# A change to a kernel

A Trainium2 kernel in raw Bass. Each change is traced through the code before it is run; then its result is given, and at the end why.

## The inputs

From the reference program:

~~~python
kernel_name = 'mk_audio_tower_d1_tok_audfeat1024_r4_6f4d16'
~~~

The reference program's inputs, by name, type and shape:

~~~text
x: float32 [8, 750, 256]
L0_tok_conv_w: float32 [256, 256, 2]
L0_tok_conv_b: float32 [256]
L0_tok_ln_gamma: float32 [256]
L0_tok_ln_beta: float32 [256]
L0_attn_Wq: float32 [1024, 256]
L0_attn_Wk: float32 [256, 256]
L0_attn_Wv: float32 [256, 256]
L0_attn_Wo: float32 [256, 1024]
L0_ffn_wg1: float32 [256, 64]
L0_ffn_bg1: float32 [64]
L0_ffn_wg2: float32 [64, 8]
L0_ffn_w_in: float32 [8, 256, 512]
L0_ffn_w_out: float32 [8, 512, 256]
~~~

## The kernel

This version passes the check below. Parts that the changes do not touch are left out, as marked.

~~~python
import concourse.bass as bass
from concourse import mybir
from contextlib import ExitStack
F32 = mybir.dt.float32
F32R = mybir.dt.float32r
I32 = mybir.dt.int32
U32 = mybir.dt.uint32
ALU = mybir.AluOpType
ACT = mybir.ActivationFunctionType
AX = mybir.AxisListType
BATCHES, FRAMES, DM = 8, 750, 256
SEQ = FRAMES // 2
P = 128
TT = -(-SEQ // P)
LAST = SEQ - (TT - 1) * P
QW = SEQ + SEQ % 2
TOK = BATCHES * SEQ
HEADS, KV, HD = 16, 4, 64
PAIRS = HEADS // 2
# ... lines 20 to 23 left out
EXPERTS, HID, TOPK, GATE = 8, 512, 2, 64
CAP = TOK + P
ROW = DM + 2
FT = (TOK * TOPK + EXPERTS * (P - 1)) // P
NOWHERE = EXPERTS * CAP
# ... lines 29 to 35 stand in the diff
assert REG == 2 * W1 and REG <= 512
LAG = 2
NP_ = 4
LATE_PAIRS = {1: PAIRS - 2, 4: PAIRS - 1}
LOWER, UPPER = slice(0, 64), slice(64, 128)
NR = 4
# ... lines 42 to 47 stand in the diff
WO = ["w0", "w1", "w2"]
XT = ["xt0", "xt1", "xt2"]
CV = ["cv0", "cv1", "cv2"]
X2T = ["x2t0", "x2t1"]
XNT = ["xnt0", "xnt1"]
RK = ["tri", "tot"]
def jobs_of(back, front, attention=True):
# ... lines 55 to 67 left out
class Turn:
    def __init__(self, b):
        self.b = b
        self.attention = not (isinstance(b, int) and b in (-1, BATCHES))
# ... lines 72 to 80 left out
            names, self.base = jobs_of(True, self.front), b * PER_TURN
        start = 0 if not isinstance(self.base, int) else self.base % 3
# ... lines 83 to 88 stand in the diff
    def upto(self, name):
        return self.base + (self.local[name] - FIRST_JOB + 1)
# ... lines 91 to 104 left out
def sent(b):
    return b * (16 * TOPK * TT)
class Link:
    def __init__(self, sem, engine):
        self.sem, self.engine, self.n = sem, engine, 0
# ... lines 110 to 113 left out
def build(nc, x, conv_w, conv_b, gamma, beta, wq, wk, wv, wo, wg1, bg1, wg2, w_in, w_out, xs, ys, rs_dram, out):
    ctx = ExitStack()
    with ctx:
        def sem(name):
            return ctx.enter_context(nc.semaphore(name))
        def sb(stack, name, shape, dt=F32):
            return stack.enter_context(nc.sbuf_tensor(name, shape, dt))
        keep = ctx
# ... lines 122 to 127 left out
        wg2_sb = sb(keep, "wg2_sb", [GATE, EXPERTS])
# ... lines 129 to 134 stand in the diff
        rstd3 = sb(keep, "rstd3", [P, TT])
# ... lines 136 to 152 left out
        carry = sb(keep, "carry", [P, TT + 1, EXPERTS])
        carry0 = sb(keep, "carry0", [P, EXPERTS])
# ... lines 155 to 160 left out
        place = sb(keep, "place", [P, TT, TOPK])
        padi = sb(keep, "padi", [1, EXPERTS], I32)
        cntf = sb(keep, "cntf", [P, EXPERTS])
# ... lines 164 to 169 stand in the diff
        tile_j = sb(keep, "tile_j", [1, FT])
        total1 = sb(keep, "total1", [1, 1])
        over = sb(keep, "over", [1, FT, EXPERTS])
        overw = sb(keep, "overw", [1, FT, EXPERTS])
        expf = sb(keep, "expf", [1, FT])
        rowf = sb(keep, "rowf", [1, FT])
        rowg = sb(keep, "rowg", [1, FT])
        past = sb(keep, "past", [1, FT])
        rowh = sb(keep, "rowh", [1, FT])
        table = sb(keep, "table", [1, 2, FT], I32)
        pad_rows = sb(keep, "pad_rows", [P, ROW])
        tick_dve = sb(keep, "tick_dve", [1, 1])
# ... lines 182 to 187 stand in the diff
        gamma_b = sb(early, "gamma_b", [P, DM])
        beta_b = sb(early, "beta_b", [P, DM])
        xth = sb(early, "xth", [P, TT, 2 * DM], F32R)
# ... lines 191 to 231 stand in the diff
        act_h = sb(late, "act_h", [P, 2, HID])
# ... lines 233 to 240 stand in the diff
        S_BANK, O_BANK, G_BANK = 0, 3, 5
# ... lines 242 to 249 left out
        filled = sem("filled")
        drained = sem("drained")
# ... lines 252 to 256 left out
        pv_done = sem("pv_done")
# ... lines 258 to 262 left out
        normed = sem("normed")
# ... lines 264 to 267 left out
        h1_ready = sem("h1_ready")
# ... lines 269 to 277 left out
        scattered = sem("scattered")
        dve_link = sem("dve_link")
        pool_link = sem("pool_link")
        pad_ready = sem("pad_ready")
# ... lines 282 to 288 stand in the diff
        fx_filled = sem("fx_filled")
# ... lines 290 to 297 left out
        fy_done = sem("fy_done")
# ... lines 299 to 301 left out
        fin_ready = sem("fin_ready")
# ... lines 303 to 313 stand in the diff
        @block.sync
        def _(sp):
            def load_x(b):
# ... lines 317 to 319 left out
                sp.dma_start(x_sb[0:LAST, TT - 1, :],
                             x[bass.ds(b, 1), (TT - 1) * P:SEQ, :].rearrange("a p f -> p (a f)")).then_inc(x_in, 16)
# ... lines 322 to 327 left out
            for i, w in enumerate((wk, wv)):
                at = ST_KV + i * 2 * KV * HD
# ... lines 330 to 342 left out
            def spread_sums(n, slot):
# ... lines 344 to 346 left out
                sp.dma_start(sums[SR:2 * SR, slot, :], ring[0:1, slot, 1, :]).then_inc(sums_in[slot], 16)
            def spread_recip(n, slot):
                sp.wait_ge(rsums_ready, n + 1)
                sp.dma_start(rs_dram[slot, :, :].rearrange("s (r c) -> (s r) c", r=SR),
                             rsums[:, slot, :]).then_inc(rsums_out, 16)
                sp.wait_ge(rsums_out, (n + 1) * 16)
# ... lines 353 to 358 stand in the diff
                    if p == 0 and not (isinstance(b, int) and b == 0):
                        spread_recip(n - 1, (p - 1) % NR)
                    spread_sums(n, p % NR)
                    if p > 0:
# ... lines 363 to 405 stand in the diff
            for b in range(BATCHES):
                sp.dma_start(fin_in[:, b, 0:TT - 1, :],
                             ys[b * SEQ:b * SEQ + (TT - 1) * P, :].rearrange("(t p) f -> p t f", p=P)
                             ).then_inc(fin_loaded[b], 16)
                sp.dma_start(fin_in[0:LAST, b, TT - 1, :],
                             ys[b * SEQ + (TT - 1) * P:(b + 1) * SEQ, :]).then_inc(fin_loaded[b], 16)
        @block.gpsimd
        def _(pool):
            g = nc.gpsimd
            link = Link(pool_link, pool)
            def tick(before):
                pool.wait_ge(ticked, before + 1)
                g.tensor_tensor(tick_pool[:, :], eps_c[0:1, 0:1], eps_c[0:1, 0:1], ALU.add).then_inc(ticked, 1)
# ... lines 419 to 473 left out
            def front_affine(b):
# ... lines 475 to 477 left out
                g.tensor_tensor(h_batch(b), xsum[:, :, :],
                                beta_b[:, :].unsqueeze(1).to_broadcast([P, TT, DM]),
                                ALU.add).then_inc(h1_ready, 1)
            def front(b):
# ... lines 482 to 491 stand in the diff
                            out=xs, out_offset=bass.IndirectOffsetOnAxis(ap=slot[:, t, k:k + 1], axis=0),
                            in_=payload[:, k, t, :], in_offset=None,
                            bounds_check=EXPERTS * CAP - 1, oob_is_err=False).then_inc(scattered, 16)
            def divide(n, p):
                slot = p % NR
                pool.wait_ge(recip_in[slot], recip_uses(n, p) * 32)
                for half in range(2):
                    rows = slice(64 * half, 64 * half + 64)
# ... lines 500 to 511 left out
            def turn(tn):
# ... lines 513 to 542 left out
            turn(Turn(BATCHES - 1))
# ... lines 544 to 561 stand in the diff
            F = ACT.Copy
            for src, dst in ((conv_b, bias2), (gamma, gamma_b), (beta, beta_b)):
                act.dma_start(dst[:, :], src.partition_broadcast(P)).then_inc(consts_in, 16)
# ... lines 565 to 592 left out
            def turn(tn):
# ... lines 594 to 606 left out
                for p in range(PAIRS):
# ... lines 608 to 627 left out
                    if p == 4 and tn.back:
                        copy_rows(b - 1)
                    if p == 5 and tn.back:
# ... lines 631 to 636 stand in the diff
            def gate(tn):
                act.wait_ge(filled, tn.upto("g"))
                s.activation(gate_t[:, :], general(tn, "g", TT * P)[0:GATE, :], ACT.Gelu,
                             bias=bg1_sb[:, 0:1]).then_inc(gate_ready, 1)
# ... lines 641 to 661 stand in the diff
            def gelu(n, u):
                act.wait_ge(fh_filled, n + 1)
                s.activation(act_h[:, u % 2, :], ps[:, 2 + u % 2, :], ACT.Gelu).then_inc(gelued, 1)
            def ft_high(n, u):
                for half, cols in enumerate(HALVES):
                    act.wait_ge(ft_filled, n * 2 + (half + 1))
                    s.activation(fhh[:, u % 2, cols], ps[:, 4 + half, 0:HID // 2], F).then_inc(ft_hi, 1)
# ... lines 669 to 674 stand in the diff
                    if more or u + 2 < UNROLL:
                        fx_high(j + 2, u + 2)
# ... lines 677 to 683 stand in the diff
                act.wait_ge(fin_ready, b + 1)
# ... lines 685 to 690 left out
        def _(dve):
            v = nc.vector
            link = Link(dve_link, dve)
            def tick():
                return v.memset(tick_dve[:, :], 0.0)
# ... lines 696 to 741 left out
            def residual(tn, b):
                for t in range(TT):
                    dve.wait_ge(filled, tn.upto(WO[t]))
                    v.tensor_tensor(h_tile(b, t), general(tn, WO[t], DM), h_tile(b, t), ALU.add
                                    ).then_inc(drained, 1)
                dve.wait_ge(drained, tn.upto(WO[TT - 1]))
                moments(lambda t: h_tile(b, t), mv3, 2, stats3)
            def back_xn(b):
                if not isinstance(b, int) or b > 0:
                    dve.wait_ge(scattered, sent(b))
                norm(lambda t: payload[:, 0, t, 0:DM], lambda t: h_tile(b, t), mv3, rstd3, 2, b + 1, xn2_ready)
            def x2t_copy(tn):
                for c in range(2):
                    dve.wait_ge(filled, tn.upto(X2T[c]))
                    v.tensor_copy(x2t[:, c, :], general(tn, X2T[c], TT * P)).then_inc(drained, 1)
            def shift(tn, b):
                dve.wait_ge(filled, tn.upto("l"))
                src = general(tn, "l", TT * EXPERTS).rearrange("p (t e) -> p t e", t=TT)
                link(v.tensor_reduce(mx[:, :, :], src, AX.X, ALU.max))
                v.tensor_tensor(shifted[:, :, :], src, mx[:, :, :].to_broadcast([P, TT, EXPERTS]),
                                ALU.subtract).then_inc(shift_ready, 1)
                dve.wait_ge(shift_ready, b + 1)
                tick().then_inc(drained, 2)
            def choose(b):
# ... lines 766 to 790 left out
            def slots(tn, b):
                dve.wait_ge(filled, tn.upto("tot"))
                tot = general(tn, "tot", TT * EXPERTS).rearrange("p (t e) -> p t e", t=TT)
                tri = general(tn, "tri", TT * EXPERTS).rearrange("p (t e) -> p t e", t=TT)
                for t in range(TT):
                    link(v.tensor_tensor(carry[:, t + 1, :], carry[:, t, :], tot[:, t, :], ALU.add))
                link(v.tensor_tensor(rank[:, :, :], carry[:, 0:TT, :], tri, ALU.add))
                tick().then_inc(drained, 2)
                v.tensor_tensor(pick0[:, :, :], hot0[:, :, :], rank[:, :, :], ALU.mult)
                v.tensor_copy(carry[:, 0, :], carry[:, TT, :])
                link(v.tensor_tensor(pick1[:, :, :], hot1[:, :, :], rank[:, :, :], ALU.mult))
                v.tensor_reduce(slotf[:, :, 0:1], pick0[:, :, :], AX.X, ALU.add)
                link(v.tensor_reduce(slotf[:, :, 1:2], pick1[:, :, :], AX.X, ALU.add))
                link(v.tensor_tensor(slotg[:, :, :], slotf[:, :, :], beyond[:, :, :], ALU.add))
                v.tensor_copy(slot[:, :, :], slotg[:, :, :]).then_inc(slots_ready, 1)
# ... lines 806 to 874 left out
            def turn(tn):
                b = tn.b
                qk_low(tn)
                for p in range(PAIRS):
# ... lines 879 to 897 left out
                        front_norm(b + 1)
# ... lines 899 to 904 stand in the diff
                        if tn.back:
# ... lines 906 to 908 left out
                    if p == 5 and tn.back:
                        shift(tn, b - 1)
                        choose(b - 1)
                    if p == 6 and tn.front:
# ... lines 913 to 975 stand in the diff
                                ALU.subtract).then_inc(fx_lo, 1)
            def ft_low(n, u):
                for half, cols in enumerate(HALVES):
                    dve.wait_ge(ft_hi, n * 2 + (half + 1))
                    v.tensor_tensor(fhl[:, u % 2, cols], ps[:, 4 + half, 0:HID // 2], fhh[:, u % 2, cols].bitcast(F32),
                                    ALU.subtract).then_inc(ft_lo, 1)
            def gated(n, u, reuse):
# ... lines 983 to 993 stand in the diff
                    gated(j, u, None if head and u < 3 else i * 32 + (16 * (u // 3)))
# ... lines 995 to 1001 stand in the diff
            dve.wait_ge(fin_clear, 1)
            for b in range(BATCHES):
# ... lines 1004 to 1006 left out
                v.tensor_tensor(o, o, h_batch(b), ALU.add).then_inc(fin_ready, 1)
        @block.tensor
        def _(pe):
# ... lines 1010 to 1015 stand in the diff
                    pe.wait_ge(drained, n - 2)
# ... lines 1017 to 1021 left out
            def transposes(tn):
                for t in range(TT):
                    claim(tn, XT[t])
                    dst = general(tn, XT[t])
# ... lines 1026 to 1069 left out
            def score(n, j):
                if not isinstance(n, int) or n >= 1:
                    pe.wait_ge(capped, n)
                for half in range(2):
                    g = 2 * (j // 4) + half
                    region = ps[:, S_BANK + half, :]
                    for kt, dst in ((0, region[:, 0:W0]), (2, region[:, W0:REG]),
                                    (1, ps[:, S_BANK + 2, half * W1:(half + 1) * W1])):
                        cols = slice(kt * P, (kt + 1) * P)
# ... lines 1079 to 1081 left out
            def values(n, p):
                pe.wait_ge(masked, n + 1)
                buf = prob[:, p % NP_, :]
                for half in range(2):
# ... lines 1086 to 1088 left out
                    dst = ps[:, O_BANK + half, :]
# ... lines 1090 to 1093 left out
                    t_.matmul(dst[:, 2 * P:QW], vo[0:LAST, 2, g, :], r[0:LAST, W0:REG],
                              start=False, stop=True).then_inc(pv_done, 1)
            def output(tn, b):
                pe.wait_ge(normed, (b + 1) * PAIRS)
                for t in range(TT):
                    claim(tn, WO[t])
                    rows = P if t < TT - 1 else QW - t * P
                    for c in range(PAIRS):
# ... lines 1102 to 1107 stand in the diff
                    claim(tn, X2T[c])
                    dst = general(tn, X2T[c], TT * P)
                    for t in range(TT):
                        last = t_.transpose(dst[:, t * P:(t + 1) * P], payload[:, 0, t, c * P:(c + 1) * P],
                                            ident[:, :])
                    last.then_inc(filled, 1)
            def router_hidden(tn, b):
                claim(tn, "g")
                pe.wait_ge(drained, tn.upto(X2T[1]))
                for c in range(2):
                    last = t_.matmul(general(tn, "g", TT * P)[0:GATE, :], wg1_sb[:, c, :], x2t[:, c, :],
                                     start=(c == 0), stop=(c == 1))
                last.then_inc(filled, 1)
            def router_logits(tn, b):
                claim(tn, "l")
                pe.wait_ge(gate_ready, b + 1)
                for t in range(TT):
                    last = t_.matmul(general(tn, "l")[:, t * EXPERTS:(t + 1) * EXPERTS],
                                     gate_t[:, t * P:(t + 1) * P], wg2_sb[:, :], start=True, stop=True)
                last.then_inc(filled, 1)
            def counts(tn, b):
                pe.wait_ge(chosen_ready, b + 1)
                for name, m in (("tri", before_m), ("tot", ones_m)):
                    claim(tn, name)
                    t_.matmul(general(tn, name, TT * EXPERTS), m[:, :],
                              chosen[:, :, :].rearrange("p t e -> p (t e)"), start=True, stop=True
                              ).then_inc(filled, 1)
# ... lines 1135 to 1177 left out
            turns(pe.Fori, turn)
# ... lines 1179 to 1189 stand in the diff
                    pe.wait_ge(fx_lo, n - 1)
# ... lines 1191 to 1194 left out
            def up(n, u, e):
                pe.wait_ge(fx_lo, n + 1)
                if not isinstance(n, int) or n >= 2:
# ... lines 1198 to 1204 stand in the diff
                for half in range(2):
                    if not isinstance(n, int) or n >= 1:
                        pe.wait_ge(ft_lo, n * 2 + (half - 1))
                    for c in (2 * half, 2 * half + 1):
                        last = t_.transpose(ps[:, 4 + half, c % 2 * P:(c % 2 + 1) * P],
# ... lines 1210 to 1235 stand in the diff
                        up(j + 1, u + 1, after)
                    if more or u + 2 < UNROLL:
                        row_transposes(j + 2, u + 2, i if u + 2 < UNROLL else i + 1)
                    down(j, u, e)
                    e = after
            pe.wait_ge(table_ready, 1)
# ... lines 1242 to 1249 stand in the diff
def kernel(x, L0_tok_conv_w, L0_tok_conv_b, L0_tok_ln_gamma, L0_tok_ln_beta, L0_attn_Wq, L0_attn_Wk, L0_attn_Wv,
# ... lines 1251 to 1277 left out
    xs = nc.dram_tensor("expert_rows", (NOWHERE + P, ROW), F32).ap()
# ... lines 1279 to 1284 left out
~~~

## The check

Each version is built for the chip and then run in the instruction-level simulator with its race detector on. The run must end, and the outputs must be finite and agree with the reference within bounds. A version can fail by a data race, a semaphore race, a deadlock, NaN or inf, wrong values, a read of memory that it has not written, or a refusal by the build. The simulator fills memory that was never written with NaN and refuses most reads of bytes that still belong to an earlier tile.

## Change 1, to the kernel above

~~~diff
--- before.py
+++ after.py
@@ -29,7 +29,13 @@
 OFF = 1 << 20
 UNROLL = 6
 HALVES = (slice(0, HID // 2), slice(HID // 2, HID))
-EARLY_EXPERTS = 4
+LISTED = BATCHES - 2
+FIRST = 24
+REST = FT - FIRST
+EW = 4 * 2 * HID
+DURING = 4
+assert FIRST % UNROLL == 0 and FIRST > 2 * UNROLL
+assert P * FIRST + EXPERTS * (P - 1) <= LISTED * SEQ * TOPK
 assert FT % UNROLL == 0 and TT == 3 and SEQ <= WINDOW + P
 W0, W1, W2 = QW, QW - P, QW - 2 * P
 REG = W0 + W2
@@ -42,6 +48,9 @@
 SR = 8
 SW = QW // SR
 assert QW % SR == 0
+AT_TRANSPOSES, AT_HIDDEN, AT_LOGITS, AT_SLOTS = 2, 3, 4, 6
+SPLITS = [(e, half) for e in range(EXPERTS) for half in range(2)]
+SPLIT_FROM = 4
 EARLY_Q = 6
 QKV = ["k0", "k1"] + [f"q{j}" for j in range(EARLY_Q)] + ["v0", "v1", "v2"]
 LATE_QS = [f"q{j}" for j in range(EARLY_Q, PAIRS)]
@@ -83,6 +92,8 @@
         self.local = {name: k for k, name in enumerate(names)}
         self.bank_start = start
     def bank(self, name):
+        if not self.attention and self.b == BATCHES and name not in WO:
+            return 2
         return (self.bank_start + self.local[name]) % 3
     def before(self, name):
         return self.base + (self.local[name] - FIRST_JOB)
@@ -129,6 +140,13 @@
         ident = sb(keep, "ident", [P, P])
         before_m = sb(keep, "before_m", [P, P])
         ones_m = sb(keep, "ones_m", [P, P])
+        stats = sb(keep, "stats", [P, TT, 6])
+        mv1 = sb(keep, "mv1", [P, TT, 2])
+        ve1 = sb(keep, "ve1", [P, TT])
+        rstd1 = sb(keep, "rstd1", [P, TT])
+        mv2 = sb(keep, "mv2", [P, TT, 2])
+        ve2 = sb(keep, "ve2", [P, TT])
+        rstd2 = sb(keep, "rstd2", [P, TT])
         stats3 = sb(keep, "stats3", [P, TT, 6])
         mv3 = sb(keep, "mv3", [P, TT, 2])
         ve3 = sb(keep, "ve3", [P, TT])
@@ -164,6 +182,9 @@
         cnti = sb(keep, "cnti", [P, EXPERTS], I32)
         cnts = sb(keep, "cnts", [P, EXPERTS], I32)
         tilesf = sb(keep, "tilesf", [P, EXPERTS])
+        starts = sb(keep, "starts", [P, EXPERTS])
+        done = sb(keep, "done", [P, EXPERTS])
+        onward = sb(keep, "onward", [P, EXPERTS])
         ends = sb(keep, "ends", [P, EXPERTS])
         lag_rows = sb(keep, "lag_rows", [P, EXPERTS])
         iota_j = sb(keep, "iota_j", [1, FT])
@@ -182,6 +203,10 @@
         tick_pool = sb(keep, "tick_pool", [1, 1])
         eps_c = sb(keep, "eps_c", [P, TT])
         early = ExitStack()
+        qs = sb(early, "qs", [P, 2, PAIRS, QW], F32R)
+        kh = sb(early, "kh", [P, KV, TT * P], F32R)
+        kl = sb(early, "kl", [P, KV, TT * P], F32R)
+        scores_bytes = 4 * (2 * PAIRS * QW + 2 * KV * TT * P)
         x_sb = sb(early, "x_sb", [P, TT, 2 * DM])
         xsum = sb(early, "xsum", [P, TT, DM])
         bias2 = sb(early, "bias2", [P, DM])
@@ -191,41 +216,26 @@
         xtl = sb(early, "xtl", [P, TT, 2 * DM], F32R)
         y_sb = sb(early, "y_sb", [P, TT, DM])
         xn = y_sb
-        stats = sb(early, "stats", [P, TT, 6])
-        mv1 = sb(early, "mv1", [P, TT, 2])
-        ve1 = sb(early, "ve1", [P, TT])
-        rstd1 = sb(early, "rstd1", [P, TT])
-        mv2 = sb(early, "mv2", [P, TT, 2])
-        ve2 = sb(early, "ve2", [P, TT])
-        rstd2 = sb(early, "rstd2", [P, TT])
         xnh = sb(early, "xnh", [P, 2, TT * P], F32R)
         xnl = sb(early, "xnl", [P, 2, TT * P], F32R)
-        qs = sb(early, "qs", [P, 2, PAIRS, QW], F32R)
-        kh = sb(early, "kh", [P, KV, TT * P], F32R)
-        kl = sb(early, "kl", [P, KV, TT * P], F32R)
-        vo = sb(early, "vo", [P, TT, KV, P])
-        prob = sb(early, "prob", [P, NP_, 3 * REG])
-        ring = sb(early, "ring", [P, NR, 2, QW])
-        sums = sb(early, "sums", [2 * SR, NR, SW])
-        rsums = sb(early, "rsums", [2 * SR, NR, SW])
-        recip = sb(early, "recip", [P, NR, QW])
-        ot = sb(early, "ot", [P, PAIRS, QW])
         cwh = sb(early, "cwh", [P, 4, DM], F32R)
         cwl = sb(early, "cwl", [P, 4, DM], F32R)
         wqh = sb(early, "wqh", [P, 2, HEADS * HD], F32R)
         wql = sb(early, "wql", [P, 2, HEADS * HD], F32R)
         wkvh = sb(early, "wkvh", [P, 2, 2, KV * HD], F32R)
         wkvl = sb(early, "wkvl", [P, 2, 2, KV * HD], F32R)
-        wo_sb = sb(early, "wo_sb", [P, PAIRS, DM])
+        prob = sb(early, "prob", [P, NP_, 3 * REG])
+        vo = sb(early, "vo", [P, TT, KV, P])
         causal = sb(early, "causal", [P, P])
         win_causal = sb(early, "win_causal", [P, 2 * W2])
+        ring = sb(early, "ring", [P, NR, 2, QW])
+        sums = sb(early, "sums", [2 * SR, NR, SW])
+        rsums = sb(early, "rsums", [2 * SR, NR, SW])
+        recip = sb(early, "recip", [P, NR, QW])
+        ot = sb(early, "ot", [P, PAIRS, QW])
+        wo_sb = sb(early, "wo_sb", [P, PAIRS, DM])
         early.close()
         late = ExitStack()
-        wih = sb(late, "wih", [P, EXPERTS * 2 * HID], F32R)
-        wil = sb(late, "wil", [P, EXPERTS * 2 * HID], F32R)
-        woh = sb(late, "woh", [P, EXPERTS * 4 * DM], F32R)
-        wol = sb(late, "wol", [P, EXPERTS * 4 * DM], F32R)
-        raw = sb(late, "raw", [P, 2, 2, 2 * HID])
         xt_rows = sb(late, "xt_rows", [P, UNROLL, ROW])
         fxh = sb(late, "fxh", [P, 2, 2 * P], F32R)
         fxl = sb(late, "fxl", [P, 2, 2 * P], F32R)
@@ -233,8 +243,13 @@
         fhh = sb(late, "fhh", [P, 2, HID], F32R)
         fhl = sb(late, "fhl", [P, 2, HID], F32R)
         y_rows = sb(late, "y_rows", [P, 3, DM])
+        work_bytes = 4 * (UNROLL * ROW + 4 * 2 * P + 6 * HID + 3 * DM)
+        assert work_bytes <= scores_bytes
+        sb(late, "behind_work", [P, (scores_bytes - work_bytes) // 4])
+        ew = sb(late, "ew", [P, EXPERTS * EW], F32R)
         late.close()
         final = ExitStack()
+        sb(final, "before_sums", [P, scores_bytes // 4])
         fin_in = sb(final, "fin_in", [P, BATCHES, TT, 2 * DM])
         final.close()
         ps = ctx.enter_context(nc.psum_tensor("ps", [P, 8, 512], F32))
@@ -282,7 +297,7 @@
         ticked = sem("ticked")
         pad_done = sem("pad_done")
         table_ready = sem("table_ready")
-        raw_in = [[sem(f"raw_in{i}{half}") for half in range(2)] for i in range(2)]
+        raw_in = [[sem(f"raw_in{e}_{half}") for half in range(2)] for e in range(EXPERTS)]
         exp_hi = sem("exp_hi")
         exp_lo = sem("exp_lo")
         rows_in = [sem(f"rows_in{i}") for i in range(UNROLL)]
@@ -303,11 +318,14 @@
         fin_stored = sem("fin_stored")
         block = ctx.enter_context(nc.Block())
         def general(turn, name, width=512):
-            return ps[:, G_BANK + turn.bank(name), 0:width]
+            at = 256 if not turn.attention and name == RK[1] else 0
+            return ps[:, G_BANK + turn.bank(name), at:min(at + width, 512)]
         def h_tile(b, t):
             return h_all[:, bass.ds((b * TT + t) * DM, DM)]
         def h_batch(b):
             return h_all[:, bass.ds(b * (TT * DM), TT * DM)].rearrange("p (t d) -> p t d", t=TT)
+        def weight(e, half, low):
+            return ew[:, e * EW + (2 * half + low) * 2 * HID:e * EW + (2 * half + low + 1) * 2 * HID]
         stage = prob[:, :, :].rearrange("p n c -> p (n c)")
         ST_CONV, ST_Q = 0, 4 * DM
         ST_KV = ST_Q + 2 * HEADS * HD
@@ -353,6 +371,13 @@
                 for half in range(2):
                     sp.dma_start(recip[64 * half:64 * half + 64, slot, :],
                                  rs_dram[slot, half, :].partition_broadcast(64)).then_inc(recip_in[slot], 16)
+            def load_expert(e, half):
+                if e == 0 and half == 0:
+                    sp.wait_ge(filled, Turn(BATCHES - 1).upto(LATE_QS[-1]))
+                    sp.wait_ge(h1_ready, BATCHES)
+                sp.dma_start(weight(e, half, 1).bitcast(F32).rearrange("p (c o) -> p c o", c=2 + 2 * half),
+                             (w_in, w_out)[half][e, :, :].rearrange("(c p) o -> p c o", p=P)
+                             ).then_inc(raw_in[e][half], 16)
             def turn_loads(b, load):
                 for p in range(PAIRS):
                     n = b * PAIRS + p
@@ -363,43 +388,43 @@
                         spread_recip(n - 1, (p - 1) % NR)
                     if p == 1 and load:
                         load()
+                    if isinstance(b, int) and b == BATCHES - 1:
+                        load_expert(*SPLITS[p])
             turn_loads(0, lambda: next_x(2))
             with sp.Fori(3, BATCHES) as loaded:
                 turn_loads(loaded - 2, lambda: next_x(loaded))
             turn_loads(BATCHES - 2, None)
             turn_loads(BATCHES - 1, None)
             spread_recip(BATCHES * PAIRS - 1, (PAIRS - 1) % NR)
-            last = Turn(BATCHES)
-            sp.wait_ge(filled, last.upto("w2"))
-            sp.wait_ge(drained, last.upto("w2"))
-            def load_expert(e):
-                for half, w in enumerate((w_in, w_out)):
-                    if e >= 2:
-                        sp.wait_ge(exp_lo, 2 * (e - 2) + half + 1)
-                    c = 2 if half == 0 else 4
-                    sp.dma_start(raw[:, e % 2, half, :].rearrange("p (c o) -> p c o", c=c),
-                                 w[e, :, :].rearrange("(c p) o -> p c o", p=P)).then_inc(raw_in[e % 2][half], 16)
-            for e in range(EARLY_EXPERTS):
-                load_expert(e)
-            sp.wait_ge(pad_ready, 1)
-            for e in range(EXPERTS):
-                row = sp.value_load(padi[0:1, e:e + 1], min_val=0, max_val=NOWHERE - P)
-                sp.dma_start(xs[bass.ds(row, P), :], pad_rows[:, :]).then_inc(pad_done, 16)
-            sp.wait_ge(table_ready, 1)
-            sp.wait_ge(pad_done, 16 * (EXPERTS + 1))
-            sp.wait_ge(scattered, sent(BATCHES))
             def load_rows(j, u, reuse):
                 row = sp.value_load(table[0:1, 1, bass.ds(j, 1)], min_val=0, max_val=NOWHERE)
                 if reuse is not None:
                     sp.wait_ge(y_out[u % 3], reuse)
                 sp.dma_start(xt_rows[:, u, :], xs[bass.ds(row, P), :]).then_inc(rows_in[u], 16)
+            def load_six(i):
+                for u in range(UNROLL):
+                    load_rows(i * UNROLL + u, u, i * 32 - 16 + 16 * (u // 3))
+            sp.wait_ge(pv_done, 2 * BATCHES * PAIRS)
+            for e, half in ((4, 0), (4, 1), (5, 0), (5, 1)):
+                load_expert(e, half)
+            sp.wait_ge(table_ready, 1)
+            sp.wait_ge(scattered, sent(LISTED))
             for u in range(UNROLL):
                 load_rows(u, u, None)
-            for e in range(EARLY_EXPERTS, EXPERTS):
-                load_expert(e)
-            with sp.Fori(1, FT // UNROLL) as i:
-                for u in range(UNROLL):
-                    load_rows(i * UNROLL + u, u, i * 32 - 16 + 16 * (u // 3))
+            sp.wait_ge(filled, Turn(BATCHES).upto("w2"))
+            for e, half in ((6, 0), (6, 1), (7, 0), (7, 1)):
+                load_expert(e, half)
+            with sp.Fori(1, FIRST // UNROLL) as i:
+                load_six(i)
+            sp.wait_ge(pad_ready, 1)
+            for e in range(EXPERTS):
+                row = sp.value_load(padi[0:1, e:e + 1], min_val=0, max_val=NOWHERE - P)
+                sp.dma_start(xs[bass.ds(row, P), :], pad_rows[:, :]).then_inc(pad_done, 16)
+            sp.wait_ge(table_ready, 2)
+            sp.wait_ge(pad_done, 16 * (EXPERTS + 1))
+            sp.wait_ge(scattered, sent(BATCHES))
+            with sp.Fori(FIRST // UNROLL, FT // UNROLL) as i:
+                load_six(i)
             sp.wait_ge(fin_clear, 1)
             for u in range(3):
                 sp.wait_ge(y_out[u], 16 * (FT // 3))
@@ -482,10 +507,10 @@
                 rstd(0, mv1, ve1, rstd1, b + 1)
                 front_affine(b)
                 rstd(1, mv2, ve2, rstd2, b + 1)
-            def dispatch(b):
+            def dispatch(b, tiles=0):
                 pool.wait_ge(slots_ready, b + 1)
                 pool.wait_ge(copy_ready, b + 1)
-                tick(b)
+                tick(b + tiles)
                 for t in range(TT):
                     for k in range(TOPK):
                         g.indirect_dma_start(
@@ -544,18 +569,22 @@
             late_divides(BATCHES - 1, lambda: None)
             dispatch(BATCHES - 2)
             rstd(2, mv3, ve3, rstd3, BATCHES)
-            dispatch(BATCHES - 1)
-            def scatter(j_done, u, fresh):
+            def scatter(j_done, u):
                 pool.wait_ge(fy_done, j_done)
-                tick(j_done + (BATCHES - 1))
+                last_dispatched = not isinstance(j_done, int) or j_done > AT_SLOTS + 1
+                tick(j_done + (BATCHES - 1 if last_dispatched else BATCHES - 2))
                 g.indirect_dma_start(
                     out=ys.rearrange("t (k d) -> (t k) d", k=TOPK),
                     out_offset=bass.IndirectOffsetOnAxis(ap=xt_rows[:, u, DM:DM + 1].bitcast(I32), axis=0),
                     in_=y_rows[:, u % 3, :], in_offset=None,
                     bounds_check=TOPK * TOK - 1, oob_is_err=False).then_inc(y_out[u % 3], 16)
-            with pool.Fori(0, FT // UNROLL) as i:
+            for j in range(2 * UNROLL):
+                if j == AT_SLOTS + 1:
+                    dispatch(BATCHES - 1, AT_SLOTS + 1)
+                scatter(j + 1, j % UNROLL)
+            with pool.Fori(2, FT // UNROLL) as i:
                 for u in range(UNROLL):
-                    scatter(i * UNROLL + (u + 1), u, False)
+                    scatter(i * UNROLL + (u + 1), u)
         @block.scalar
         def _(act):
             s = nc.scalar
@@ -631,6 +660,8 @@
                         router_exp(b - 1)
                     if p == 6 and tn.front:
                         xnt_hi(tn)
+                    if isinstance(b, int) and b == BATCHES - 1 and p >= SPLIT_FROM:
+                        expert_hi(*SPLITS[p - SPLIT_FROM])
             def copy_rows(b):
                 act.wait_ge(xn2_ready, b + 1)
                 s.activation(payload[:, 1, :, 0:DM], payload[:, 0, :, 0:DM], F).then_inc(copy_ready, 1)
@@ -641,21 +672,22 @@
             def router_exp(b):
                 act.wait_ge(shift_ready, b + 1)
                 s.activation(expd[:, :, :], shifted[:, :, :], ACT.Exp).then_inc(expd_ready, 1)
+            def expert_hi(e, half):
+                act.wait_ge(raw_in[e][half], 16)
+                s.activation(weight(e, half, 0), weight(e, half, 1).bitcast(F32), F).then_inc(exp_hi, 1)
             turns(act.Fori, turn)
-            def expert_hi(e):
-                for half, dst in enumerate((wih, woh)):
-                    act.wait_ge(raw_in[e % 2][half], 16 * (e // 2 + 1))
-                    s.activation(dst[:, e * 1024:(e + 1) * 1024], raw[:, e % 2, half, :], F).then_inc(exp_hi, 1)
             last = Turn(BATCHES)
             for pair in (PAIRS - 2, PAIRS - 1):
                 raise_a((BATCHES - 1) * PAIRS + pair, pair)
-            expert_hi(0)
-            copy_rows(BATCHES - 1)
-            expert_hi(1)
-            gate(last)
-            router_exp(BATCHES - 1)
-            for e in range(2, EXPERTS):
-                expert_hi(e)
+            for e, half in SPLITS[PAIRS - SPLIT_FROM:]:
+                expert_hi(e, half)
+            def beside(j):
+                if j == AT_TRANSPOSES:
+                    copy_rows(BATCHES - 1)
+                if j == AT_HIDDEN:
+                    gate(last)
+                if j == AT_LOGITS + 1:
+                    router_exp(BATCHES - 1)
             def fx_high(n, u):
                 act.wait_ge(fx_filled, n + 1)
                 s.activation(fxh[:, u % 2, :], ps[:, u % 2, 0:2 * P], F).then_inc(fx_hi, 1)
@@ -669,6 +701,8 @@
             def six(base, more):
                 for u in range(UNROLL):
                     j = base + u
+                    if isinstance(j, int):
+                        beside(j)
                     ft_high(j, u)
                     if more or u + 1 < UNROLL:
                         gelu(j + 1, u + 1)
@@ -677,7 +711,9 @@
             fx_high(0, 0)
             fx_high(1, 1)
             gelu(0, 0)
-            with act.Fori(0, FT // UNROLL - 1) as i:
+            six(0, True)
+            six(UNROLL, True)
+            with act.Fori(2, FT // UNROLL - 1) as i:
                 six(i * UNROLL, True)
             six(FT - UNROLL, False)
             for b in range(BATCHES):
@@ -899,6 +935,8 @@
                     if p == 2:
                         if tn.front:
                             front_moments(b + 1)
+                        if isinstance(b, int) and b == BATCHES - 1:
+                            first_table()
                         if tn.back:
                             residual(tn, b - 1)
                     if p == 3:
@@ -913,63 +951,102 @@
                         xnt_lo(tn, hi_count(b, PAIRS + 5))
                     if p > LAG:
                         invert(n - LAG - 1, p - LAG - 1)
-            def expert_lo(e):
-                for half, (dst, high) in enumerate(((wil, wih), (wol, woh))):
-                    dve.wait_ge(exp_hi, 2 * e + half + 1)
-                    v.tensor_tensor(dst[:, e * 1024:(e + 1) * 1024], raw[:, e % 2, half, :],
-                                    high[:, e * 1024:(e + 1) * 1024].bitcast(F32), ALU.subtract
-                                    ).then_inc(exp_lo, 1)
+                    if isinstance(b, int) and b == BATCHES - 1 and p >= SPLIT_FROM:
+                        expert_lo(*SPLITS[p - SPLIT_FROM])
+            def expert_lo(e, half):
+                dve.wait_ge(exp_hi, 2 * e + half + 1)
+                v.tensor_tensor(weight(e, half, 1), weight(e, half, 1).bitcast(F32),
+                                weight(e, half, 0).bitcast(F32), ALU.subtract).then_inc(exp_lo, 1)
+            def prefix(tiles):
+                link(v.tensor_copy(ends[:, 0:1], tiles[:, 0:1]))
+                for e in range(1, EXPERTS):
+                    link(v.tensor_tensor(ends[:, e:e + 1], ends[:, e - 1:e], tiles[:, e:e + 1], ALU.add))
+            def whole_tiles(extra):
+                link(v.tensor_tensor(cntf[:, :], carry[:, 0, :], carry0[:, :], ALU.subtract))
+                link(v.tensor_scalar(cntf[:, :], cntf[:, :], float(extra), None, ALU.add))
+                link(v.tensor_copy(cnti[:, :], cntf[:, :]))
+                link(v.tensor_scalar(cnts[:, :], cnti[:, :], 7, None, ALU.logical_shift_right))
+                link(v.tensor_copy(tilesf[:, :], cnts[:, :]))
+                link(v.tensor_scalar(lag_rows[:, :], tilesf[:, :], float(-P), float(CAP), ALU.mult, ALU.add))
+            def rows_of_tiles(n):
+                link(v.tensor_tensor(over[:, 0:n, :], ends[0:1, :].unsqueeze(1).to_broadcast([1, n, EXPERTS]),
+                                     tile_j[:, 0:n].unsqueeze(2).to_broadcast([1, n, EXPERTS]), ALU.is_le))
+                v.tensor_reduce(expf[:, 0:n], over[:, 0:n, :], AX.X, ALU.add)
+                link(v.tensor_tensor(overw[:, 0:n, :], over[:, 0:n, :],
+                                     lag_rows[0:1, :].unsqueeze(1).to_broadcast([1, n, EXPERTS]), ALU.mult))
+                link(v.tensor_reduce(rowf[:, 0:n], overw[:, 0:n, :], AX.X, ALU.add))
+                link(v.scalar_tensor_tensor(rowg[:, 0:n], tile_j[:, 0:n], float(P), rowf[:, 0:n],
+                                            ALU.mult, ALU.add))
+            def first_table():
+                whole_tiles(0)
+                prefix(tilesf)
+                link(v.tensor_copy(tile_j[:, :], iota_j[:, :]))
+                rows_of_tiles(FIRST)
+                v.tensor_copy(table[:, 0, 0:FIRST], expf[:, 0:FIRST])
+                link(v.tensor_tensor(starts[:, :], ends[:, :], tilesf[:, :], ALU.subtract))
+                v.tensor_scalar(starts[:, :], starts[:, :], float(FIRST), None, ALU.min)
+                link(v.tensor_scalar(ends[:, :], ends[:, :], float(FIRST), None, ALU.min))
+                link(v.tensor_tensor(done[:, :], ends[:, :], starts[:, :], ALU.subtract))
+                v.memset(onward[:, :], 0.0)
+                link(v.tensor_copy(table[:, 1, 0:FIRST], rowg[:, 0:FIRST]))
+                v.tensor_tensor(onward[:, 0:EXPERTS - 1], done[:, 1:EXPERTS], done[:, 0:EXPERTS - 1], ALU.subtract
+                                ).then_inc(table_ready, 1)
+                dve.wait_ge(table_ready, 1)
+            def second_table_lists():
+                v.tensor_copy(padi[:, :], carry[0:1, 0, :]).then_inc(pad_ready, 1)
+                whole_tiles(P - 1)
+                link(v.tensor_tensor(tilesf[:, :], tilesf[:, :], done[:, :], ALU.subtract))
+                v.scalar_tensor_tensor(lag_rows[:, :], done[:, :], float(P), lag_rows[:, :], ALU.mult, ALU.add)
+                prefix(tilesf)
+                link(v.scalar_tensor_tensor(lag_rows[:, :], onward[:, :], float(P), lag_rows[:, :],
+                                            ALU.mult, ALU.add))
+                link(v.tensor_scalar(total1[:, :], ends[0:1, EXPERTS - 1:EXPERTS], -1.0, None, ALU.add))
+            def second_table():
+                v.tensor_scalar(past[:, 0:REST], iota_j[:, 0:REST], total1[:, 0:1], None, ALU.is_gt)
+                link(v.tensor_scalar(tile_j[:, 0:REST], iota_j[:, 0:REST], total1[:, 0:1], None, ALU.min))
+                rows_of_tiles(REST)
+                v.tensor_copy(table[:, 0, FIRST:FT], expf[:, 0:REST])
+                link(v.tensor_scalar(rowf[:, 0:1], done[0:1, 0:1], float(P), None, ALU.mult))
+                link(v.tensor_scalar(rowg[:, 0:REST], rowg[:, 0:REST], rowf[:, 0:1], None, ALU.add))
+                link(v.scalar_tensor_tensor(rowh[:, 0:REST], past[:, 0:REST], float(NOWHERE), rowg[:, 0:REST],
+                                            ALU.mult, ALU.add))
+                link(v.tensor_scalar(rowh[:, 0:REST], rowh[:, 0:REST], float(NOWHERE), None, ALU.min))
+                v.tensor_copy(table[:, 1, FIRST:FT], rowh[:, 0:REST]).then_inc(table_ready, 1)
             turn(Turn(0))
+            before = link.n
             turn(Turn(1))
             start = link.n
+            assert start - before == LINKS, (start, before, LINKS)
             with dve.Fori(2, BATCHES - 1) as b:
                 link.n = (b - 2) * LINKS + start
                 turn(Turn(b))
             link.n = start + LINKS * (BATCHES - 3)
-            before_last = link.n
             turn(Turn(BATCHES - 1))
-            assert link.n - before_last == LINKS - 2, (link.n, before_last, LINKS)
             last_turn = Turn(BATCHES)
             last_pair = BATCHES * PAIRS - 1
             raise_b(last_pair - 1, PAIRS - 2)
             raise_b(last_pair, PAIRS - 1)
             for back in (2, 1, 0):
                 invert(last_pair - back, PAIRS - 1 - back)
+            for e, half in SPLITS[PAIRS - SPLIT_FROM:-4]:
+                expert_lo(e, half)
             residual(last_turn, BATCHES - 1)
             back_xn(BATCHES - 1)
-            expert_lo(0)
-            x2t_copy(last_turn)
-            expert_lo(1)
-            shift(last_turn, BATCHES - 1)
-            choose(BATCHES - 1)
-            slots(last_turn, BATCHES - 1)
-            v.tensor_tensor(cntf[:, :], carry[:, 0, :], carry0[:, :], ALU.subtract)
-            v.tensor_copy(padi[:, :], carry[0:1, 0, :]).then_inc(pad_ready, 1)
-            dve.wait_ge(pad_ready, 1)
-            link(v.tensor_scalar(cntf[:, :], cntf[:, :], float(P - 1), None, ALU.add))
-            link(v.tensor_copy(cnti[:, :], cntf[:, :]))
-            link(v.tensor_scalar(cnts[:, :], cnti[:, :], 7, None, ALU.logical_shift_right))
-            link(v.tensor_copy(tilesf[:, :], cnts[:, :]))
-            v.tensor_scalar(lag_rows[:, :], tilesf[:, :], float(-P), float(CAP), ALU.mult, ALU.add)
-            link(v.tensor_copy(ends[:, 0:1], tilesf[:, 0:1]))
-            for e in range(1, EXPERTS):
-                link(v.tensor_tensor(ends[:, e:e + 1], ends[:, e - 1:e], tilesf[:, e:e + 1], ALU.add))
-            link(v.tensor_scalar(total1[:, :], ends[0:1, EXPERTS - 1:EXPERTS], -1.0, None, ALU.add))
-            v.tensor_scalar(past[:, :], iota_j[:, :], total1[:, 0:1], None, ALU.is_gt)
-            link(v.tensor_scalar(tile_j[:, :], iota_j[:, :], total1[:, 0:1], None, ALU.min))
-            link(v.tensor_tensor(over[:, :, :], ends[0:1, :].unsqueeze(1).to_broadcast([1, FT, EXPERTS]),
-                                 tile_j[:, :].unsqueeze(2).to_broadcast([1, FT, EXPERTS]), ALU.is_le))
-            v.tensor_reduce(expf[:, :], over[:, :, :], AX.X, ALU.add)
-            link(v.tensor_tensor(overw[:, :, :], over[:, :, :],
-                                 lag_rows[0:1, :].unsqueeze(1).to_broadcast([1, FT, EXPERTS]), ALU.mult))
-            link(v.tensor_reduce(rowf[:, :], overw[:, :, :], AX.X, ALU.add))
-            link(v.scalar_tensor_tensor(rowg[:, :], tile_j[:, :], float(P), rowf[:, :], ALU.mult, ALU.add))
-            v.tensor_copy(table[:, 0, :], expf[:, :])
-            link(v.scalar_tensor_tensor(rowh[:, :], past[:, :], float(NOWHERE), rowg[:, :], ALU.mult, ALU.add))
-            link(v.tensor_scalar(rowh[:, :], rowh[:, :], float(NOWHERE), None, ALU.min))
-            v.tensor_copy(table[:, 1, :], rowh[:, :]).then_inc(table_ready, 1)
-            for e in range(2, EXPERTS):
-                expert_lo(e)
+            for e, half in SPLITS[-4:]:
+                expert_lo(e, half)
+            def beside(j):
+                if j == AT_HIDDEN:
+                    x2t_copy(last_turn)
+                if j == AT_LOGITS:
+                    shift(last_turn, BATCHES - 1)
+                if j == AT_LOGITS + 1:
+                    choose(BATCHES - 1)
+                if j == AT_SLOTS:
+                    slots(last_turn, BATCHES - 1)
+                if j == AT_SLOTS + 1:
+                    second_table_lists()
+                if j == AT_SLOTS + 2:
+                    second_table()
             def fx_low(n, u):
                 dve.wait_ge(fx_hi, n + 1)
                 v.tensor_tensor(fxl[:, u % 2, :], ps[:, u % 2, 0:2 * P], fxh[:, u % 2, :].bitcast(F32),
@@ -983,11 +1060,13 @@
                 if reuse is not None:
                     dve.wait_ge(y_out[u % 3], reuse)
                 dve.wait_ge(fy_filled, n + 1)
-                v.tensor_scalar(y_rows[:, u % 3, :], ps[:, 6 + u % 2, 0:DM], xt_rows[:, u % UNROLL, DM + 1:ROW],
+                v.tensor_scalar(y_rows[:, u % 3, :], ps[:, 6, 0:DM], xt_rows[:, u % UNROLL, DM + 1:ROW],
                                 None, ALU.mult).then_inc(fy_done, 1)
             def six(i, base, head, more):
                 for u in range(UNROLL):
                     j = base + u
+                    if isinstance(j, int):
+                        beside(j)
                     ft_low(j, u)
                     if more or u + 2 < UNROLL:
                         fx_low(j + 2, u + 2)
@@ -995,7 +1074,8 @@
             fx_low(0, 0)
             fx_low(1, 1)
             six(0, 0, True, True)
-            with dve.Fori(1, FT // UNROLL - 1) as i:
+            six(1, UNROLL, False, True)
+            with dve.Fori(2, FT // UNROLL - 1) as i:
                 six(i, i * UNROLL, False, True)
             six(FT // UNROLL - 1, FT - UNROLL, False, False)
             v.memset(fin_in[:, :, TT - 1, :], 0.0).then_inc(fin_clear, 1)
@@ -1010,6 +1090,10 @@
             t_ = nc.tensor
             def claim(tn, name):
                 n = tn.before(name)
+                if isinstance(n, int) and not tn.attention and tn.b == BATCHES and name not in WO:
+                    if name not in ("l", "tot"):
+                        pe.wait_ge(drained, n)
+                    return
                 if not isinstance(n, int):
                     pe.wait_ge(drained, n - 2)
                 elif n >= 3:
@@ -1102,6 +1186,18 @@
                         last = t_.matmul(general(tn, WO[t], DM)[0:rows, :], ot[:, c, t * P:t * P + rows],
                                          wo_sb[:, c, :], start=(c == 0), stop=(c == PAIRS - 1))
                     last.then_inc(filled, 1)
+            def last_output(tn):
+                for pairs in ((0, 1, 2, 3), (4, 5), (6, 7)):
+                    pe.wait_ge(normed, (BATCHES - 1) * PAIRS + (pairs[-1] + 1))
+                    for t in range(TT):
+                        if pairs[0] == 0:
+                            claim(tn, WO[t])
+                        rows = P if t < TT - 1 else QW - t * P
+                        for c in pairs:
+                            last = t_.matmul(general(tn, WO[t], DM)[0:rows, :], ot[:, c, t * P:t * P + rows],
+                                             wo_sb[:, c, :], start=(c == 0), stop=(c == PAIRS - 1))
+                        if pairs[-1] == PAIRS - 1:
+                            last.then_inc(filled, 1)
             def x2_transposes(tn, b):
                 pe.wait_ge(xn2_ready, b + 1)
                 for c in range(2):
@@ -1179,11 +1275,7 @@
             last_turn = Turn(BATCHES)
             for pair in (PAIRS - 2, PAIRS - 1):
                 values((BATCHES - 1) * PAIRS + pair, pair)
-            output(last_turn, BATCHES - 1)
-            x2_transposes(last_turn, BATCHES - 1)
-            router_hidden(last_turn, BATCHES - 1)
-            router_logits(last_turn, BATCHES - 1)
-            counts(last_turn, BATCHES - 1)
+            last_output(last_turn)
             def row_transposes(n, u, i):
                 pe.wait_ge(rows_in[u % UNROLL], (i + 1) * 16)
                 if not isinstance(n, int) or n >= 2:
@@ -1198,7 +1290,7 @@
                     pe.wait_ge(gelued, n - 1)
                 three(ps[:, 2 + u % 2, :],
                       [(fxh[:, u % 2, c * P:(c + 1) * P], fxl[:, u % 2, c * P:(c + 1) * P],
-                        wih[:, bass.ds(e * 1024 + c * HID, HID)], wil[:, bass.ds(e * 1024 + c * HID, HID)])
+                        ew[:, bass.ds(e * EW + c * HID, HID)], ew[:, bass.ds(e * EW + (2 + c) * HID, HID)])
                        for c in range(2)]).then_inc(fh_filled, 1)
             def h_transposes(n, u):
                 pe.wait_ge(gelued, n + 1)
@@ -1210,26 +1302,38 @@
                                             act_h[:, u % 2, c * P:(c + 1) * P], ident[:, :])
                     last.then_inc(ft_filled, 1)
             def down(n, u, e):
-                if not isinstance(n, int) or n >= 2:
-                    pe.wait_ge(fy_done, n - 1)
-                dst = ps[:, 6 + u % 2, 0:DM]
+                if not isinstance(n, int) or n >= 1:
+                    pe.wait_ge(fy_done, n)
+                dst = ps[:, 6, 0:DM]
                 for half in range(2):
                     pe.wait_ge(ft_lo, n * 2 + (half + 1))
                     for c in (2 * half, 2 * half + 1):
                         cols = slice(c * P, (c + 1) * P)
-                        at = bass.ds(e * 1024 + c * DM, DM)
-                        t_.matmul(dst, fhh[:, u % 2, cols], woh[:, at], start=(c == 0), stop=False)
-                        t_.matmul(dst, fhh[:, u % 2, cols], wol[:, at], start=False, stop=False)
-                        last = t_.matmul(dst, fhl[:, u % 2, cols], woh[:, at], start=False, stop=(c == 3))
+                        high = ew[:, bass.ds(e * EW + 4 * HID + c * DM, DM)]
+                        low = ew[:, bass.ds(e * EW + 6 * HID + c * DM, DM)]
+                        t_.matmul(dst, fhh[:, u % 2, cols], high, start=(c == 0), stop=False)
+                        t_.matmul(dst, fhh[:, u % 2, cols], low, start=False, stop=False)
+                        last = t_.matmul(dst, fhl[:, u % 2, cols], high, start=False, stop=(c == 3))
                 last.then_inc(fy_filled, 1)
             def expert_of(j):
                 e = pe.value_load(table[0:1, 0, bass.ds(j, 1)], min_val=0, max_val=EXPERTS - 1)
                 pe.wait_ge(exp_lo, e * 2 + 2)
                 return e
+            def beside(j):
+                if j == AT_TRANSPOSES:
+                    x2_transposes(last_turn, BATCHES - 1)
+                if j == AT_HIDDEN:
+                    router_hidden(last_turn, BATCHES - 1)
+                if j == AT_LOGITS:
+                    router_logits(last_turn, BATCHES - 1)
+                if j == AT_SLOTS:
+                    counts(last_turn, BATCHES - 1)
             def six(i, base, more):
                 e = expert_of(base)
                 for u in range(UNROLL):
                     j = base + u
+                    if isinstance(j, int):
+                        beside(j)
                     h_transposes(j, u)
                     if more or u + 1 < UNROLL:
                         after = expert_of(j + 1)
@@ -1242,8 +1346,11 @@
             row_transposes(0, 0, 0)
             row_transposes(1, 1, 0)
             up(0, 0, expert_of(0))
+            pe.wait_ge(drained, last_turn.upto("w2"))
             six(0, 0, True)
-            with pe.Fori(1, FT // UNROLL - 1) as i:
+            six(1, UNROLL, True)
+            pe.wait_ge(table_ready, 2)
+            with pe.Fori(2, FT // UNROLL - 1) as i:
                 six(i, i * UNROLL, True)
             six(FT // UNROLL - 1, FT - UNROLL, False)
 LINKS = 19
~~~

### Trace

1. Hunks in order.
- Constants: `FIRST = 24`, `REST`, `EW = 4096`, `AT_TRANSPOSES, AT_HIDDEN, AT_LOGITS, AT_SLOTS = 2, 3, 4, 6`.
- `Turn.bank`: every non-WO job of the last turn goes to bank index 2.
- Keep pool: the statistics move in; `starts`, `done`, `onward` are new.
- Early, late and final pools are reordered; `ew` replaces wih, wil, woh, wol and raw.
- `raw_in` is per expert and half. `general` puts "tot" at column 256.
- SP: weights load during turn 7, rows start from a first table, pads come later.
- Pool: the last dispatch moves between scatters.
- ACT, DVE and PE: `expert_hi`/`expert_lo` move; `beside(j)` runs the last router steps inside the expert tiles.
- DVE: two tables. PE: new `claim`, `last_output`, and `down` on bank 6 only.

2. Do the constants hold? SEQ = 375, TOK = 3000, and FT = (6000 + 1016)//128 = 54, so 54 % 6 = 0. 24 % 6 = 0 and 24 > 12. 128·24 + 1016 = 4088 against 6·375·2 = 4500. All the asserts hold.

3. Space. QW = 376, so `scores_bytes` = 4·(6016 + 3072) = 36352. `work_bytes` = 4·(1548 + 1024 + 3072 + 768) = 25648, so that assert holds. Late is 36352 + 131072 = 167424 bytes. The old late pool had the same 131072 of weights, 16384 of raw and 25648 of work, which is more. Early only loses the statistics to keep. No growth of note.

4. Which early bytes does `ew` cover? Counted past the scores block:
- x_sb ends at 6144, xsum at 9216, the three constants at 12288, xth/xtl at 24576, y_sb at 27648, xnh/xnl at 33792.
- cwh/cwl end at 41984, wqh/wql at 58368, wkvh/wkvl at 66560.
- Experts 0 to 3 end at about 65536, inside the front-end buffers. `load_expert(0, 0)` waits for `filled` of the last late q and for `h1_ready` 8, so the projections have finished and the front-end data is consumed.

5. Experts 4 and 5 end at about 98304. prob ends at 90368, vo at 96512, causal at 97024, win_causal at 97984. At least the last 320 bytes of `weight(5, 1, 1)` therefore lie on ring slot 0, half 0. SP waits `pv_done` 128, after `spread_recip(63)`. Is the divide of pair 60, the last user of slot 0, ordered before that load? The waits of the raise and invert helpers and the body of `divide` are left out. This remains a possible race that the printed lines do not settle.

6. PSUM banks under the new scheme. The expert loop uses 0/1 for rows, 2/3 for up, 4/5 for h transposes and 6 for down. The last router jobs use G_BANK + 2 = 7. WO jobs spread over 5, 6, 7. PE runs `pe.wait_ge(drained, last_turn.upto("w2"))` before `six(0, 0, True)`, so banks 5 to 7 are free before tile 0. `down` waits `fy_done` n, which is the previous evacuation of its single bank. No collision here.

7. `last_output` interleaves groups over t, but each t has its own bank, so one `start` does not clear another group's bits. The closing increments come once per t with pairs (6, 7). Three fills, as before.

8. Now the single router bank and `claim`. In the last turn a non-WO job other than "l" and "tot" executes `pe.wait_ge(drained, n)` with n = `before(name)`, meaning that every earlier job is drained. Let D = `upto("w2")`. `before("x2t0")` = D, met after `residual`. `before("x2t1")` = D + 1, since PE fills X2T[0] then X2T[1], and `filled`/`drained` numbering follows that order; `upto` is `before` + 1.

9. Who supplies D + 1? The printed increment is `v.tensor_copy(x2t[:, c, :], ...).then_inc(drained, 1)` for c = 0, in `x2t_copy`. DVE calls it from `beside(j)` only at `j == AT_HIDDEN`, that is j = 3. PE calls `x2_transposes` at `j == AT_TRANSPOSES`, that is j = 2. The later drain increments, in `shift` and `slots`, come at j = 4 and 6, so they cannot substitute.

10. Trips by hand.
- PE j = 0: h_transposes(0), up(1), row_transposes(2), down(0).
- PE j = 1: h_transposes(1), up(2), row_transposes(3), down(1). `ft_filled` stands at 4.
- PE j = 2: `beside(2)` comes first. It transposes c = 0 into bank 7 and increments `filled` to D + 1. Then `claim(tn, X2T[1])` waits `drained` ≥ D + 1. `h_transposes(2, 2)` is behind this wait.
- DVE j = 2: `beside(2)` matches nothing. `ft_low(2)` waits `ft_hi` ≥ 5.
- ACT j = 2: `copy_rows`, needing only `xn2_ready` 8, then `ft_high(2)` waits `ft_filled` ≥ 5.
- `ft_filled` 5 comes only from `h_transposes(2)`.

11. Can DVE get to `beside(3)` some other way? In its `six`, j = 3 follows ft_low(2), fx_low(4) and gated(2) in program order, and the semaphore wait stops the queue at ft_low(2). Can PE pass its claim by earlier surplus? DVE's increments of `drained` up to tile 2 bring it to D, and its next is the copy of x2t0, so the count carries no surplus. The PE queue's reordering concerns weight loads only and does not pass a semaphore wait to reach h_transposes(2). Cycle: PE waits for DVE's x2t0 copy, DVE for ACT's ft_hi 5, ACT for PE's ft_filled 5.

12. The other moved jobs, briefly. "g" at PE j = 3 and the copy at DVE j = 3 would agree. "l" at j = 4 skips the claim but waits `gate_ready`, with ACT `gate` at j = 3. "tri" at j = 6 needs the drain by `shift` at DVE j = 4, and "tot" has its own columns from 256. Only x2t1 asks for a drain that its partner issues one tile too late.

13. Tables. `first_table` gives 24 tiles of whole lists; `expert_of(12)` during tile 11 reads entry 12 of the first table. `pe.wait_ge(table_ready, 2)` precedes tile 12, but `second_table` at DVE j = 8 would be past by then. Pool's `tick` from tile 7 on matches: scatter(8) waits 8 + 7 + 1 after dispatch's tick(7 + 7). No earlier stop.

14. Weighing. The cycle in steps 8 to 11 occurs on every schedule at expert tile 2. The overlap of step 5 would be touched earlier, but whether it is unordered depends on omitted lines. The forecast is that the run stops with PE waiting on `drained`, and DVE and ACT waiting behind it.

Verdict before the run: it deadlocks (chance of passing: 4 in 100).

### Result

The version failed with a data race.

~~~text
RaceCondition: Single-core race (core 0)
WRITE(ew) without proper synchronization with prior op READ(ring) which is Pool instruction #274, but this WRITE is only synchronized with Pool instructions through #273. The current op is SDMA packets on HWDGE queue of SP (qSPDynamicHW) engines 0,1,2,3,4,5,6,7,8,9,10,11,12,13,14,15 (#356 on engine 0).
Prior Instruction I-1257 :  PL TensorTensor wait:S[recip_in0]>=512 out=[dt.float32@ot_set+1504:[[3008, 64], [1, 376]]] in=[dt.float32@ring_set:[[3008, 64], [1, 376]], dt.float32@recip_set:[[1504, 64], [1, 376]]] op=AluOpType.mult 
Current Instruction I-434 :  SP DMACopy out=[dt.float32@ew_set+23552:[[32768, 128], [256, 4], [1, 256]]] in=[dt.float32@w_out_set+655360:[[256, 128], [32768, 4], [1, 256]]] queue=qSPDynamicHW mode=Copy oob_is_err=True cce_op=AluOpType.bypass single_packet=False ant_dge_precooked=True  update:S[raw_in5_1]+=16
~~~

## Trying a fix

Step 5 found the race: `load_expert(5, 1)` writes `ew` from element 23552, whose last bytes, 320 or more, lie on `ring` slot 0. Pool #274 is pair 60's divide, its wait 512 = 16·32, ordered only through #273; `normed` 61 closes it. Steps 8 to 11 found the deadlock behind it: `x2t_copy` belongs at `AT_TRANSPOSES`.

~~~diff
--- before.py
+++ after.py
@@ -406,4 +406,5 @@
                     load_rows(i * UNROLL + u, u, i * 32 - 16 + 16 * (u // 3))
             sp.wait_ge(pv_done, 2 * BATCHES * PAIRS)
+            sp.wait_ge(normed, (BATCHES - 1) * PAIRS + 5)
             for e, half in ((4, 0), (4, 1), (5, 0), (5, 1)):
                 load_expert(e, half)
@@ -1036,5 +1037,5 @@
                 expert_lo(e, half)
             def beside(j):
-                if j == AT_HIDDEN:
+                if j == AT_TRANSPOSES:
                     x2t_copy(last_turn)
                 if j == AT_LOGITS:
~~~

`last_output` counts `normed` once per pair, so 61 means pair 60 is divided; its reciprocals are already sent, so SP adds no cycle. At tile 2 DVE then drains x2t0 while PE waits in its second claim, and neither needs tile 2's own transposes. Later router jobs meet their partners. The remaining risk is in row loads of `xs` beside the last dispatches, the second table, and the left-out body of `divide`. Chance of passing: 77 in 100.

The patched version passed the check.

The run bears out both mends together; neither hunk was tested alone, and the patched version was not run on a chip. The patch cures the race: SP now waits for the divide itself. That `normed` rises after the divide's reads rests on its left-out body. The loads (4, 0), (4, 1) and (5, 0) touch no `ring` bytes and do not need that wait; it could stand just before `load_expert(5, 1)`.

## Why change 1 failed

The rule that decides the case: a load over aliased bytes must be ordered after their last reader, and no later pair reuses slot 0, so no reuse wait covers it. The rule comes from the code and the message.

Before the change, SP waited for `filled` and `drained` of the last "w2" before any expert load. That follows `output`, which waits for `normed` of every pair.

A chip is exposed too: the Trainium skill's architecture page calls unsynchronised access to one memory a real hazard. Whether the bytes would clash in a given run was not tried on a chip.

The trace in hindsight. Step 5 had the buffer, the slot and the exact pair, then left them as "a possible race that the printed lines do not settle". Step 14 ranked this below the deadlock.

Step 5 was right that the bodies left out could hold an order, so the printed lines alone do not prove the race; the message does. They did make it the likelier reading. The wait printed just before the four loads of experts 4 and 5 is on `pv_done`, a PE count, and the last `spread_recip` before it waits on `rsums_ready` and `rsums_out`; neither names the divide. The detector needs no actual clash, only a missing order, and this load is met before expert tile 2.

The cycle of steps 8 to 11 stands by the code, but the failing run stopped earlier, so it was never seen in a run, and step 14's forecast that the run stops with PE waiting on `drained` was false. The patched version lacks it: DVE copies at `AT_TRANSPOSES`, the tile at which PE transposes.

To carry over. When a load is moved ahead of the barrier that closed a phase and its buffer aliases that phase's buffers, compare the ranges in bytes and, for each buffer overlapped, name what orders the load after the last reads and writes of those bytes on every engine. Waits for slot reuse do not cover the last use.
